# A change to a kernel

A Trainium2 kernel in raw Bass. Each change is traced through the code before it is run; then its result is given, and at the end why.

## The inputs

From the reference program:

~~~python
kernel_name = 'mk_cond_resid_d2_seqx_r2_6278c0'
_drawn_inputs = setup_inputs
def setup_inputs(seed: int=0):
    np.random.seed(seed)
    _w = jnp.asarray
    def _rec_inputs():
        import jax
        import jax.numpy as jnp
        _rk = jax.random.key(seed)
        x = -7.109e-05 + 0.9999 * jax.random.normal(jax.random.fold_in(_rk, 1), (32, 128, 2048), jnp.float32)
        _lenS = 128 - jax.random.randint(jax.random.fold_in(_rk, 7), (32,), 0, max(1, 128 // 4) + 1, jnp.int32)
        _lenS2 = 128 - jax.random.randint(jax.random.fold_in(_rk, 8), (32,), 0, max(1, 128 // 4) + 1, jnp.int32)
        itok_B_0_15 = jax.random.randint(jax.random.fold_in(_rk, 11), (32,), 0, 16, jnp.int32)
        itok_B_3_7 = jax.random.randint(jax.random.fold_in(_rk, 12), (32,), 3, 8, jnp.int32)
        return (x, itok_B_0_15, itok_B_3_7)
    x, itok_B_0_15, itok_B_3_7 = _rec_inputs()
    def _L0_cond_setup():
        import jax, jax.numpy as jnp
        import numpy as np
        B, C, T = (64, 128, 2048)
        S, D = (16, 128)
        key = jax.random.key(seed)
        k1, k2, k3 = jax.random.split(key, 3)
        x = jax.random.normal(k1, (B, C, T), dtype=jnp.float32)
        condition = jax.random.randint(k2, (B,), 0, S, dtype=jnp.int64)
        bound = float(np.sqrt(6.0 / C))
        weights = jax.random.uniform(k3, (S, C, D), dtype=jnp.float32, minval=-bound, maxval=bound)
        return {'x': x, 'condition': condition, 'weights': weights}
    _L0_cond_all = _L0_cond_setup()
    _L0_cond_in = {k: v for k, v in _L0_cond_all.items() if k in ('weights',)}
    del _L0_cond_all
    def _L1_cond_setup():
        import jax, jax.numpy as jnp
        import numpy as np
        MAX_LORAS, OUT, IN = (8, 2048, 2048)
        B, S = (4, 1024)
        key = jax.random.key(seed)
        k1, k2, k3 = jax.random.split(key, 3)
        x = jax.random.normal(k1, (B, S, IN), dtype=jnp.float32)
        weight = jax.random.normal(k2, (MAX_LORAS, OUT, IN), dtype=jnp.float32) * 0.02
        adapter_ids = jax.random.randint(k3, (B,), 0, MAX_LORAS, dtype=jnp.int32)
        return {'x': x, 'weight': weight, 'adapter_ids': adapter_ids}
    _L1_cond_all = _L1_cond_setup()
    _L1_cond_in = {k: v for k, v in _L1_cond_all.items() if k in ('weight',)}
    del _L1_cond_all
    return {'x': x, 'itok_B_0_15': itok_B_0_15, 'itok_B_3_7': itok_B_3_7, 'L0_cond_weights': _L0_cond_in['weights'], 'L1_cond_weight': _L1_cond_in['weight']}
def setup_inputs(seed=0):
    import zlib
    import numpy as np
    out = dict(_drawn_inputs(seed))
    spreads = {}
    factors = {}
    for name, (base, spread) in spreads.items():
        noise = np.random.default_rng([zlib.crc32(name.encode()), seed]).standard_normal(out[name].shape)
        drawn = base * np.exp(spread * noise) if base else spread * noise
        out[name] = jnp.asarray(drawn.astype(out[name].dtype))
    for name, factor in factors.items():
        out[name] = (out[name] * factor).astype(out[name].dtype)
    return out
~~~

## The kernel

This version passes the check below. Lines that stand in the diff are not repeated here, as marked.

~~~python
from contextlib import ExitStack
import concourse.bass as bass
from concourse import mybir
F32 = mybir.dt.float32
F32R = mybir.dt.float32r
I32 = mybir.dt.int32
ALU = mybir.AluOpType
COPY = mybir.ActivationFunctionType.Copy
AX_X = mybir.AxisListType.X
ds = bass.ds
P = 128
B = 32
T = 2048
NC = 512
CHUNKS = T // NC
STEPS = CHUNKS * B
KB = T // P
SQ = 32
QUAD = P // SQ
# ... lines 20 to 27 stand in the diff
DMA = 16
def build(nc, x, cond, adapter, w0, w1, out):
    ctx = ExitStack()
    with ctx:
        def sb(name, shape, dt=F32):
            return ctx.enter_context(nc.sbuf_tensor(name, shape, dt))
        def ps(name, shape):
# ... lines 35 to 75 stand in the diff
        sort_mm = sem("sort_mm")
        group_tables = sem("group_tables")
        step_tables = sem("step_tables")
        w_loaded = [sem(f"w_loaded{s}") for s in range(2)]
        w_diag = sem("w_diag")
        w_half_turned = sem("w_half_turned")
# ... lines 82 to 98 stand in the diff
            return eng.value_load(tab[row:row + 1, ds(t, 1)], min_val=0, max_val=most)
        def of_group(eng, row, q, most):
            return eng.value_load(group_tab[row:row + 1, ds(q, 1)], min_val=0, max_val=most)
        def count_groups(eng):
            return by_step(eng, GROUP, STEPS - 1, MAXQ - 1) + 1
# ... lines 104 to 110 stand in the diff
                row = of_group(sp, ROW, q, rows.shape[0] - NC)
                chunk = rows[ds(row, NC), :].rearrange("(a p) i -> p a i", p=SQ)
                for m in range(PIECES):
# ... lines 114 to 120 stand in the diff
            sp.wait_ge(step_tables, 1)
            with sp.Fori(1, count_groups(sp)) as q:
# ... lines 123 to 195 stand in the diff
                        act.wait_ge(w_half_turned, m + 1)
                    else:
                        act.wait_ge(w_turned, m + 3)
# ... lines 199 to 252 stand in the diff
        def _(dve):
            done = [0]
            def link(instruction):
                done[0] += 1
                instruction.then_inc(sort_step, 1)
# ... lines 258 to 264 stand in the diff
            done[0] += 2
# ... lines 266 to 276 stand in the diff
            dve.wait_ge(ids_loaded, 2 * DMA)
            link(nc.vector.scalar_tensor_tensor(
# ... lines 279 to 285 stand in the diff
            nc.vector.tensor_scalar(not_before, key_row, col("key"), None, ALU.is_ge).then_inc(sort_step, 1)
            done[0] += 3
            dve.wait_ge(sort_step, done[0])
            nc.vector.tensor_scalar(before_group, key_row, col("group_key"), None, ALU.is_lt).then_inc(sort_step, 1)
            nc.vector.reduce_sum(col("rank"), before, AX_X).then_inc(sort_step, 1)
            done[0] += 2
            dve.wait_ge(sort_step, done[0])
            link(nc.vector.reduce_sum(col("start"), before_group, AX_X))
# ... lines 294 to 303 stand in the diff
                                                in1=col("row"), op0=ALU.mult, op1=ALU.add))
# ... lines 305 to 340 stand in the diff
                    at = m * KP * NC + h * HALF
                    dve.wait_ge(w_rounded, 2 * m + h + 1)
                    last = nc.vector.tensor_tensor(w_low[:, at:at + HALF], w_turn[:, h * HALF:(h + 1) * HALF],
# ... lines 344 to 369 stand in the diff
            pe.wait_ge(sort_step, RANKED)
            nc.tensor.matmul(group_ps, not_before, col("first"), start=True, stop=True).then_inc(sort_mm, 1)
            pe.wait_ge(sort_step, GROUPED)
# ... lines 373 to 418 stand in the diff
def kernel(**inputs):
    import numpy as np
    import concourse.bacc as bacc
    from concourse.bass_utils import run_bass_kernel_spmd
    nc = bacc.Bacc("TRN2", target_bir_lowering=False, num_devices=1, dynamic_dma_scratch_size=1024)
    arrays, args = {}, []
    for name in _INS:
        a = np.ascontiguousarray(inputs[name])
        arrays[f"in_{name}"] = a
        args.append(nc.dram_tensor(f"in_{name}", a.shape, mybir.dt.from_np(a.dtype), kind="ExternalInput").ap())
    args.append(nc.dram_tensor("out", (B, P, T), F32, kind="ExternalOutput").ap())
    build(nc, *args)
    r = run_bass_kernel_spmd(nc, [arrays], core_ids=[0])
    return r.results[0]["out"]
~~~

## The check

Each version is built for the chip and then run in the instruction-level simulator with its race detector on. The run must end, and the outputs must be finite and agree with the reference within bounds. A version can fail by a data race, a semaphore race, a deadlock, NaN or inf, wrong values, a read of memory that it has not written, or a refusal by the build. The simulator fills memory that was never written with NaN and refuses most reads of bytes that still belong to an earlier tile.

## Change 1, to the kernel above

~~~diff
--- before.py
+++ after.py
@@ -20,8 +20,8 @@
 PIECES = 4
 KP = KB // PIECES
 PF = SQ * KP
+XF = T // QUAD
 OA = NC // SQ
-TURN = 6
 WBUF = KB * NC
 HALF = KP * NC // 2
 MAXQ = 32
@@ -35,41 +35,43 @@
             return ctx.enter_context(nc.psum_tensor(name, shape, F32))
         def sem(name):
             return ctx.enter_context(nc.semaphore(name))
-        y_dram = nc.dram_tensor("y_scratch", (B, P, T), F32, kind="Internal").ap()
         w_high = sb("w_high", [P, 2 * WBUF], F32R)
         w_low = sb("w_low", [P, 2 * WBUF], F32R)
         w_nat = [sb(f"w_nat{s}", [P, OA * PF]) for s in range(2)]
         w_turn = sb("w_turn", [P, KP * NC])
-        y_high = [sb(f"y_high{s}", [P, KB * P], F32R) for s in range(2)]
-        y_low = [sb(f"y_low{s}", [P, KB * P], F32R) for s in range(2)]
-        seq = [sb(f"seq{s}", [P, T]) for s in range(2)]
-        y_raw = sb("y_raw", [P, KB * P])
-        ring = [*seq, y_raw]
-        a0 = [sb(f"a0_{s}", [P, P]) for s in range(2)]
+        x_nat = sb("x_nat", [P, QUAD * XF])
+        x_turn = sb("x_turn", [P, KB * P])
+        x_high = [sb(f"x_high{s}", [P, KB * P], F32R) for s in range(2)]
+        x_low = [sb(f"x_low{s}", [P, KB * P], F32R) for s in range(2)]
+        z_raw = sb("z_raw", [P, NC])
+        z_high = sb("z_high", [P, NC], F32R)
+        z_low = sb("z_low", [P, NC], F32R)
+        a_full = sb("a_full", [P, P])
+        a_high = sb("a_high", [P, P], F32R)
+        a_low = sb("a_low", [P, P], F32R)
         out_sb = [sb(f"out_sb{s}", [P, NC]) for s in range(2)]
-        ident_zero = sb("ident_zero", [P, (2 * CHUNKS - 1) * P])
-        ident = ident_zero[:, (CHUNKS - 1) * P:CHUNKS * P]
+        ident = sb("ident", [P, P])
         chunk_seq, counting, key_row, not_before, at_step, own, before, before_group, hot = (
-            y_raw[:, i * P:(i + 1) * P] for i in range(9))
+            x_turn[:, i * P:(i + 1) * P] for i in range(9))
         by_group = hot[:, 0:2 * MAXQ]
         part_i = sb("part_i", [P, 1], I32)
         seq_i = sb("seq_i", [P, 1], I32)
         quad_i = sb("quad_i", [P, 1], I32)
         ids_row = sb("ids_row", [P, B], I32)
-        cond_i = sb("cond_i", [B, 1], I32)
-        cols = sb("cols", [P, 16])
+        cond_i = sb("cond_i", [P, 1], I32)
+        cols = sb("cols", [P, 15])
         COLS = ["seq", "cond", "result", "group", "first_row", "first_eye", "one",
-                "quad", "key", "group_key", "rank", "start", "first", "row", "eye", "group2"]
+                "quad", "key", "group_key", "rank", "start", "first", "row", "next_group"]
         def col(first, last=None):
             return cols[:, COLS.index(first):COLS.index(last or first) + 1]
         SEQ, COND, RESULT, GROUP = range(4)
-        step_tab = sb("step_tab", [4, STEPS], I32)
-        buffer_tab = sb("buffer_tab", [4, STEPS], I32)
-        ROW, EYE, FREE = range(3)
+        step_tab = sb("step_tab", [4, STEPS + 2], I32)
+        buffer_tab = sb("buffer_tab", [4, STEPS + 2], I32)
+        ROW, EYE, FIRST = range(3)
         group_tab = sb("group_tab", [3, 2 * MAXQ + 2], I32)
-        y_ps = ps("y_ps", [P, KB * P])
-        out_ps = [ps(f"out_ps{s}", [P, NC]) for s in range(2)]
-        group_ps, group_tab_ps, step_ps = out_ps[1][:, 0:1], out_ps[1][0:3, P:P + 2 * MAXQ], out_ps[0][0:4, 0:STEPS]
+        z_ps = [ps(f"z_ps{s}", [P, NC]) for s in range(2)]
+        out_ps = ps("out_ps", [P, NC])
+        group_ps, group_tab_ps, step_ps = z_ps[1][:, 0:1], z_ps[1][0:3, P:P + 2 * MAXQ], z_ps[0][0:4, 0:STEPS]
         ids_loaded = sem("ids_loaded")
         consts_made = sem("consts_made")
         sort_step = sem("sort_step")
@@ -82,17 +84,19 @@
         w_turned = sem("w_turned")
         w_rounded = sem("w_rounded")
         w_ready = sem("w_ready")
-        seq_loaded = [sem(f"seq_loaded{s}") for s in range(2)]
-        y_loaded = [sem(f"y_loaded{r}") for r in range(3)]
-        a_loaded = [sem(f"a_loaded{s}") for s in range(2)]
+        x_loaded = sem("x_loaded")
+        x_turned = sem("x_turned")
+        x_high_made = sem("x_high_made")
+        x_split = sem("x_split")
+        a_loaded = sem("a_loaded")
         a_ready = sem("a_ready")
-        y_made = sem("y_made")
-        y_high_made = sem("y_high_made")
-        y_raw_made = sem("y_raw_made")
-        y_split = sem("y_split")
-        y_stored = sem("y_stored")
+        a_high_made = sem("a_high_made")
+        a_split = sem("a_split")
         gemm_done = sem("gemm_done")
-        out_free = sem("out_free")
+        z_copied = sem("z_copied")
+        z_split = sem("z_split")
+        out_made = sem("out_made")
+        out_copied = sem("out_copied")
         out_stored = [sem(f"out_stored{s}") for s in range(2)]
         block = ctx.enter_context(nc.Block())
         def by_step(eng, row, t, most, tab=step_tab):
@@ -104,7 +108,7 @@
         @block.sync
         def _(sp):
             sp.dma_start(ids_row[:], adapter.partition_broadcast(P)).then_inc(ids_loaded, DMA)
-            sp.dma_start(cond_i[:], cond.rearrange("(b o) -> b o", o=1)).then_inc(ids_loaded, DMA)
+            sp.dma_start(cond_i[:], bass.AP(cond.tensor, 0, [[0, CHUNKS], [1, B], [1, 1]])).then_inc(ids_loaded, DMA)
             sp.wait_ge(group_tables, 1)
             rows = w1.rearrange("e o i -> (e o) i")
             def load_group(q):
@@ -114,7 +118,7 @@
                     s = m % 2
                     sp.wait_ge(w_turned, q * PIECES + m + 1)
                     for b in range(QUAD):
-                        i0 = (m * QUAD + b) * PF
+                        i0 = b * (T // QUAD) + m * PF
                         sp.dma_start(w_nat[s][b * SQ:(b + 1) * SQ, :].rearrange("p (a f) -> p a f", f=PF),
                                      chunk[:, :, i0:i0 + PF]).then_inc(w_loaded[s], DMA)
             load_group(0)
@@ -123,73 +127,85 @@
                 load_group(q)
         @block.gpsimd
         def _(pool):
-            nc.gpsimd.memset(ident_zero[:], 0.0).then_inc(consts_made, 1)
+            nc.gpsimd.memset(ident[:], 0.0).then_inc(consts_made, 1)
             nc.gpsimd.iota(chunk_seq.rearrange("p (c b) -> p c b", b=B), [[256, CHUNKS], [1, B]], channel_multiplier=0,
                            allow_small_or_imprecise_dtypes=True).then_inc(consts_made, 1)
             nc.gpsimd.iota(counting, [[1, P]], channel_multiplier=0,
                            allow_small_or_imprecise_dtypes=True).then_inc(consts_made, 1)
             nc.gpsimd.iota(part_i[:], [[0, 1]], channel_multiplier=1).then_inc(consts_made, 1)
             pool.wait_ge(consts_made, 1)
-            nc.gpsimd.affine_select(out=ident, in_=ident, compare_op=ALU.not_equal, fill=1.0, base=0,
+            nc.gpsimd.affine_select(out=ident[:], in_=ident[:], compare_op=ALU.not_equal, fill=1.0, base=0,
                                     pattern=[[-1, P]], channel_multiplier=1).then_inc(consts_made, 1)
             pool.wait_ge(consts_made, 5)
-            def first_weights(p, s):
-                pool.wait_ge(a_loaded[s], (p + 1) * DMA)
-                nc.gpsimd.tensor_tensor(a0[s][:], a0[s][:], ident, ALU.add).then_inc(a_ready, 1)
-            def low_part(t, s, raw):
-                pool.wait_ge(y_high_made, t + 1)
-                nc.gpsimd.tensor_tensor(y_low[s][:], raw, y_high[s][:], ALU.subtract).then_inc(y_split, 1)
-            def low_part_0(t, s):
-                pool.wait_ge(y_raw_made, t + 1)
-                low_part(t, s, y_raw[:])
-            first_weights(0, 0)
-            with pool.Fori(0, B // 2 - 1) as p:
-                first_weights(p, 1)
-                low_part_0(2 * p, 0)
-                first_weights(p + 1, 0)
-                low_part_0(2 * p + 1, 1)
-            first_weights(B // 2 - 1, 1)
-            low_part_0(B - 2, 0)
-            low_part_0(B - 1, 1)
-            with pool.Fori(0, (STEPS - B) // TURN) as k:
-                for d in range(TURN):
-                    low_part(k * TURN + (B + d), d % 2, ring[d % 3][:])
+            def x_rest(t, s):
+                pool.wait_ge(x_high_made, t + 1)
+                nc.gpsimd.tensor_tensor(x_low[s][:], x_turn[:], x_high[s][:], ALU.subtract).then_inc(x_split, 1)
+            def z_rest(t):
+                pool.wait_ge(z_copied, 2 * t + 2)
+                nc.gpsimd.tensor_tensor(z_low[:], z_raw[:], z_high[:], ALU.subtract).then_inc(z_split, 1)
+            def a_parts(t):
+                pool.wait_ge(a_loaded, (t + 1) * DMA)
+                nc.gpsimd.tensor_tensor(a_full[:], a_full[:], ident[:], ALU.add).then_inc(a_ready, 1)
+                pool.wait_ge(a_high_made, t + 1)
+                nc.gpsimd.tensor_tensor(a_low[:], a_full[:], a_high[:], ALU.subtract).then_inc(a_split, 1)
+            x_rest(0, 0)
+            x_rest(1, 1)
+            a_parts(0)
+            with pool.Fori(0, STEPS // 2 - 1) as p:
+                for s in (1, 0):
+                    t = 2 * p + (2 - s)
+                    z_rest(t - 1)
+                    x_rest(t + 1, 1 - s)
+                    a_parts(t)
+            z_rest(STEPS - 2)
+            a_parts(STEPS - 1)
+            z_rest(STEPS - 1)
         @block.scalar
         def _(act):
-            act.sem_inc(out_free, 2)
-            def load_x(p, s):
-                b = by_step(act, SEQ, 2 * p + s, B - 1)
-                c = by_step(act, COND, 2 * p + s, w0.shape[0] - 1)
-                act.dma_start(seq[s][:], x[ds(b, 1), :, :].rearrange("o c t -> (o c) t")).then_inc(seq_loaded[s], DMA)
-                act.dma_start(a0[s][:], w0[ds(c, 1), :, :].rearrange("o c d -> (o c) d")).then_inc(a_loaded[s], DMA)
-            def load_y(t, r):
+            act.sem_inc(out_copied, 1)
+            def load_x(t):
                 b = by_step(act, SEQ, t, B - 1)
-                act.dma_start(ring[r][:], y_dram[ds(b, 1), :, :].rearrange("o p n -> (o p) n")).then_inc(y_loaded[r], DMA)
-            def take_y(t, s, first=False):
-                act.wait_ge(y_made, t + 1)
-                if not first:
-                    act.wait_ge(gemm_done, t)
-                nc.scalar.activation(y_high[s][:], y_ps[:], COPY).then_inc(y_high_made, 1)
-                if not first:
-                    act.wait_ge(y_stored, t * DMA)
-                    act.wait_ge(y_split, t)
-                nc.scalar.activation(y_raw[:], y_ps[:], COPY).then_inc(y_raw_made, 1)
-                b = by_step(act, SEQ, t, B - 1)
-                act.wait_ge(y_raw_made, t + 1)
-                act.dma_start(y_dram[ds(b, 1), :, :].rearrange("o p n -> (o p) n"), y_raw[:]).then_inc(y_stored, DMA)
-            def take_result(p, s, first=False):
-                t = 2 * p + s
+                for j in range(QUAD):
+                    act.dma_start(x_nat[j * SQ:(j + 1) * SQ, :].rearrange("p (a f) -> p a f", a=QUAD),
+                                  x[ds(b, 1), :, j * XF:(j + 1) * XF].rearrange("o (a p) f -> p (o a) f", p=SQ))\
+                        .then_inc(x_loaded, DMA)
+            def load_a(t):
+                c = by_step(act, COND, t, w0.shape[0] - 1)
+                act.dma_start(a_full[:], w0[ds(c, 1), :, :].rearrange("o c d -> (o c) d")).then_inc(a_loaded, DMA)
+            def take_x(t, s):
+                act.wait_ge(x_turned, t + 1)
+                nc.scalar.activation(x_high[s][:], x_turn[:], COPY).then_inc(x_high_made, 1)
+            def take_z(t, s):
+                act.wait_ge(gemm_done, t + 2)
+                nc.scalar.activation(z_raw[:], z_ps[s][:], COPY).then_inc(z_copied, 1)
+                nc.scalar.activation(z_high[:], z_ps[s][:], COPY).then_inc(z_copied, 1)
+            def take_out(t, s, stored):
                 at = by_step(act, RESULT, t, B * P * T - NC)
-                if not first:
-                    act.wait_ge(out_stored[s], p * DMA)
-                act.wait_ge(gemm_done, t + 2)
-                nc.scalar.activation(out_sb[s][:], out_ps[s][:], COPY).then_inc(out_free, 1)
-                act.wait_ge(out_free, t + 3)
+                if stored is not None:
+                    act.wait_ge(out_stored[s], stored * DMA)
+                act.wait_ge(out_made, t + 1)
+                nc.scalar.activation(out_sb[s][:], out_ps[:], COPY).then_inc(out_copied, 1)
+                act.wait_ge(out_copied, t + 2)
                 act.dma_start(bass.AP(out.tensor, at, [[T, P], [1, NC]]), out_sb[s][:]).then_inc(out_stored[s], DMA)
+            def take_a(t):
+                act.wait_ge(a_ready, t + 1)
+                nc.scalar.activation(a_high[:], a_full[:], COPY).then_inc(a_high_made, 1)
+            def beside(t, s, stored, more=True):
+                take_z(t - 1, 1 - s)
+                act.wait_ge(a_split, t)
+                load_a(t)
+                if more:
+                    take_x(t + 1, 1 - s)
+                    load_x(t + 2)
+                take_out(t - 1, 1 - s, stored)
+                take_a(t)
+            act.wait_ge(consts_made, 5)
+            nc.scalar.activation(out_sb[0][:, 0:1], ident[:, 0:1], COPY)
             act.wait_ge(step_tables, 1)
-            load_x(0, 0)
-            act.wait_ge(w_loaded[0], QUAD * DMA)
-            load_x(0, 1)
+            load_x(0)
+            load_a(0)
+            take_x(0, 0)
+            load_x(1)
             for m in range(PIECES):
                 for h in range(2):
                     if h == 0:
@@ -199,54 +215,17 @@
                     at = m * KP * NC + h * HALF
                     nc.scalar.activation(w_high[:, at:at + HALF], w_turn[:, h * HALF:(h + 1) * HALF], COPY)\
                         .then_inc(w_rounded, 1)
-                if m == 0:
-                    act.wait_ge(y_made, 1)
-                    load_x(1, 0)
-                    take_y(0, 0, first=True)
-            act.wait_ge(y_made, 2)
-            load_x(1, 1)
-            take_y(1, 1)
-            take_result(0, 0, first=True)
-            act.wait_ge(y_made, 3)
-            load_x(2, 0)
-            take_y(2, 0)
-            take_result(0, 1, first=True)
-            with act.Fori(1, B // 2 - 2) as p:
-                act.wait_ge(y_made, 2 * p + 2)
-                load_x(p + 1, 1)
-                take_y(2 * p + 1, 1)
-                take_result(p, 0)
-                act.wait_ge(y_made, 2 * p + 3)
-                load_x(p + 2, 0)
-                take_y(2 * p + 2, 0)
-                take_result(p, 1)
-            p = B // 2 - 2
-            act.wait_ge(y_made, B - 2)
-            load_x(p + 1, 1)
-            take_y(B - 3, 1)
-            take_result(p, 0)
-            for t in (B - 3, B - 2):
-                act.wait_ge(y_made, t + 2)
-                load_y(t + 3, (t + 3) % B)
-                take_y(t + 1, (t + 1) % 2)
-                take_result(t // 2, t % 2)
-            act.wait_ge(y_stored, B * DMA)
-            def later_step(k, d, load=True):
-                t = k * TURN + (B + d)
-                act.wait_ge(y_loaded[d % 3], (k * (TURN // 3) + (d // 3 + 1)) * DMA)
-                act.wait_ge(gemm_done, t)
-                nc.scalar.activation(y_high[d % 2][:], ring[d % 3][:], COPY).then_inc(y_high_made, 1)
-                if load:
-                    act.wait_ge(y_split, t)
-                    load_y(t + 2, (d + 2) % 3)
-                take_result(k * (TURN // 2) + (B + d - 1) // 2, (d + 1) % 2)
-            turns = (STEPS - B) // TURN
-            with act.Fori(0, turns - 1) as k:
-                for d in range(TURN):
-                    later_step(k, d)
-            for d in range(TURN):
-                later_step(turns - 1, d, load=d < TURN - 2)
-            take_result(STEPS // 2 - 1, 1)
+            take_x(1, 1)
+            load_x(2)
+            take_a(0)
+            beside(1, 1, None)
+            beside(2, 0, None)
+            with act.Fori(1, STEPS // 2 - 1) as p:
+                beside(2 * p + 1, 1, p)
+                beside(2 * p + 2, 0, p)
+            beside(STEPS - 1, 1, STEPS // 2 - 1, more=False)
+            take_z(STEPS - 1, 1)
+            take_out(STEPS - 1, 1, STEPS // 2 - 1)
             for s in range(2):
                 act.wait_ge(out_stored[s], STEPS // 2 * DMA)
         @block.vector
@@ -258,7 +237,8 @@
                 dve.wait_ge(sort_step, done[0])
             dve.sem_inc(w_turned, 2)
             nc.vector.memset(cols[:], 0.0).then_inc(sort_step, 1)
-            done[0] = 1
+            nc.vector.memset(step_tab[:], 0).then_inc(sort_step, 1)
+            done[0] = 2
             dve.wait_ge(consts_made, 5)
             nc.vector.tensor_scalar(seq_i[:], part_i[:], B - 1, None, ALU.bitwise_and).then_inc(sort_step, 1)
             nc.vector.tensor_scalar(quad_i[:], part_i[:], P - B, None, ALU.bitwise_and).then_inc(sort_step, 1)
@@ -266,11 +246,9 @@
             dve.wait_ge(sort_step, done[0])
             nc.vector.tensor_copy(col("seq"), seq_i[:]).then_inc(sort_step, 1)
             nc.vector.tensor_copy(col("quad"), quad_i[:]).then_inc(sort_step, 1)
-            nc.vector.tensor_scalar(col("eye"), quad_i[:], -float(P // B), float((CHUNKS - 1) * P), ALU.mult,
-                                    ALU.add).then_inc(sort_step, 1)
             nc.vector.tensor_scalar(col("result"), quad_i[:], float(NC // B), None, ALU.mult).then_inc(sort_step, 1)
             nc.vector.memset(col("one"), 1.0).then_inc(sort_step, 1)
-            done[0] += 5
+            done[0] += 4
             dve.wait_ge(sort_step, done[0])
             link(nc.vector.scalar_tensor_tensor(out=col("result"), in0=col("seq"), scalar=float(P * T),
                                                 in1=col("result"), op0=ALU.mult, op1=ALU.add))
@@ -279,7 +257,7 @@
                 out=key_row.rearrange("p (c b) -> p c b", b=B),
                 in0=ids_row[:].unsqueeze(1).to_broadcast([P, CHUNKS, B]), scalar=float(B),
                 in1=chunk_seq.rearrange("p (c b) -> p c b", b=B), op0=ALU.mult, op1=ALU.add))
-            link(nc.vector.tensor_tensor(own, key_row, ident, ALU.mult))
+            link(nc.vector.tensor_tensor(own, key_row, ident[:], ALU.mult))
             link(nc.vector.reduce_sum(col("key"), own, AX_X))
             nc.vector.tensor_scalar(before, key_row, col("key"), None, ALU.is_lt).then_inc(sort_step, 1)
             nc.vector.tensor_tensor(col("group_key"), col("key"), col("seq"), ALU.subtract).then_inc(sort_step, 1)
@@ -294,10 +272,10 @@
             link(nc.vector.tensor_tensor(col("first"), col("rank"), col("start"), ALU.is_equal))
             assert done[0] == RANKED
             nc.vector.tensor_scalar(at_step, counting, col("rank"), None, ALU.is_equal).then_inc(sort_step, 1)
-            nc.vector.tensor_copy(col("cond")[0:B, :], cond_i[:]).then_inc(sort_step, 1)
+            nc.vector.tensor_copy(col("cond"), cond_i[:]).then_inc(sort_step, 1)
             nc.vector.tensor_scalar(col("row"), col("quad"), -float(T // B * 256 // B - NC // B), None,
                                     ALU.mult).then_inc(sort_step, 1)
-            nc.vector.tensor_tensor(col("first_eye"), col("eye"), col("first"), ALU.mult).then_inc(sort_step, 1)
+            nc.vector.tensor_tensor(col("first_eye"), col("quad"), col("first"), ALU.mult).then_inc(sort_step, 1)
             done[0] += 4
             dve.wait_ge(sort_step, done[0])
             link(nc.vector.scalar_tensor_tensor(out=col("row"), in0=col("group_key"), scalar=float(T // B),
@@ -305,36 +283,42 @@
             nc.vector.tensor_tensor(col("first_row"), col("row"), col("first"), ALU.mult).then_inc(sort_step, 1)
             dve.wait_ge(sort_mm, 1)
             nc.vector.tensor_scalar(col("group"), group_ps, -1.0, None, ALU.add).then_inc(sort_step, 1)
-            nc.vector.tensor_scalar(col("group2"), group_ps, 1.0, None, ALU.add).then_inc(sort_step, 1)
+            nc.vector.tensor_copy(col("next_group"), group_ps).then_inc(sort_step, 1)
             done[0] += 3
             dve.wait_ge(sort_step, done[0])
             nc.vector.tensor_scalar(by_group[:, 0:MAXQ], counting[:, 0:MAXQ], col("group"), None,
                                     ALU.is_equal).then_inc(sort_step, 1)
-            nc.vector.tensor_scalar(by_group[:, MAXQ:], counting[:, 0:MAXQ], col("group2"), None,
+            nc.vector.tensor_scalar(by_group[:, MAXQ:], counting[:, 0:MAXQ], col("next_group"), None,
                                     ALU.is_ge).then_inc(sort_step, 1)
             done[0] += 2
             assert done[0] == GROUPED
             dve.wait_ge(sort_mm, 2)
             nc.vector.tensor_copy(group_tab[:, 0:2 * MAXQ], group_tab_ps).then_inc(group_tables, 1)
             dve.wait_ge(sort_mm, 3)
-            link(nc.vector.tensor_copy(step_tab[:], step_ps))
+            link(nc.vector.tensor_copy(step_tab[:, 0:STEPS], step_ps))
             nc.vector.tensor_scalar(buffer_tab[:], step_tab[:], 1, WBUF.bit_length() - 1, ALU.bitwise_and,
                                     ALU.logical_shift_left).then_inc(step_tables, 1)
-            def add_identity(q, m, eye):
-                s = m % 2
-                dve.wait_ge(w_loaded[s], (q * 2 + m // 2 + 1) * (QUAD * DMA))
-                squares = bass.AP(w_nat[s], 0, [[OA * PF, P], [KP * PF, QUAD], [PF + SQ, KP], [1, SQ]])
-                one = ident_zero[:, ds(eye + m * P, P)]
-                one = one.rearrange("p (b c) -> p b c", c=SQ).unsqueeze(2).to_broadcast([P, QUAD, KP, SQ])
+            def add_identity(n, m, eye):
+                squares = bass.AP(w_nat[m % 2], m * KP * PF, [[OA * PF, P], [PF + SQ, KP], [1, SQ]])
+                one = ident[:, ds(eye, SQ)].unsqueeze(1).to_broadcast([P, KP, SQ])
                 nc.vector.tensor_tensor(squares, squares, one, ALU.add).then_inc(w_diag, 1)
-                dve.wait_ge(w_diag, q * PIECES + m + 1)
+                dve.wait_ge(w_diag, n + 1)
             def turn(m, r0, r1):
-                nat = w_nat[m % 2][:].rearrange("p (a c r) -> p r a c", r=KP, c=SQ)
+                nat = w_nat[m % 2][:].rearrange("p (a r c) -> p r a c", r=KP, c=SQ)
                 turned = w_turn[:].rearrange("p (r a c) -> p r a c", r=KP, c=SQ)
                 return nc.vector.transpose(turned[:, r0:r1], nat[:, r0:r1])
-            eye = of_group(dve, EYE, 0, (CHUNKS - 1) * P)
+            def turn_x(t):
+                dve.wait_ge(x_loaded, t * (QUAD * DMA) + QUAD * DMA)
+                if not (isinstance(t, int) and t == 0):
+                    dve.wait_ge(x_split, t)
+                nc.vector.transpose(x_turn[:].rearrange("p (k a c) -> p k a c", a=QUAD, c=SQ),
+                                    x_nat[:].rearrange("p (a k c) -> p k a c", a=QUAD, c=SQ))\
+                    .then_inc(x_turned, 1)
+            eye = of_group(dve, EYE, 0, P - SQ)
+            turn_x(0)
             for m in range(PIECES):
-                add_identity(0, m, eye)
+                dve.wait_ge(w_loaded[m % 2], (m // 2 + 1) * (QUAD * DMA))
+                add_identity(m, m, eye)
                 turn(m, 0, KP // 2).then_inc(w_half_turned, 1)
                 turn(m, KP // 2, KP).then_inc(w_turned, 1)
                 for h in range(2):
@@ -344,26 +328,40 @@
                                                    w_high[:, at:at + HALF], ALU.subtract)
                 last.then_inc(w_ready, 1)
                 dve.wait_ge(w_ready, m + 1)
-            def prepare(q, buf, eye):
-                for m in range(PIECES):
+            turn_x(1)
+            def prepare(q, buf, eye, pieces):
+                for m in pieces:
                     n = q * PIECES + m
                     at = buf * WBUF + m * KP * NC
                     high = w_high[:, at:at + KP * NC]
                     low = w_low[:, at:at + KP * NC]
-                    add_identity(q, m, eye)
+                    dve.wait_ge(w_loaded[m % 2], (q * 2 + m // 2 + 1) * (QUAD * DMA))
+                    add_identity(n, m, eye)
                     turn(m, 0, KP).then_inc(w_turned, 1)
                     dve.wait_ge(w_turned, n + 3)
                     nc.vector.tensor_copy(high, w_turn[:]).then_inc(w_rounded, 1)
                     dve.wait_ge(w_rounded, n + PIECES + 1)
                     nc.vector.tensor_tensor(low, w_turn[:], high, ALU.subtract).then_inc(w_ready, 1)
                     dve.wait_ge(w_ready, n + 1)
-            prepare(1, 1, of_group(dve, EYE, 1, (CHUNKS - 1) * P))
-            with dve.Fori(2, count_groups(dve), 2) as q:
-                eyes = [of_group(dve, EYE, q + buf, (CHUNKS - 1) * P) for buf in range(2)]
-                frees = [of_group(dve, FREE, q + (MAXQ + buf), STEPS) for buf in range(2)]
-                for buf in range(2):
-                    dve.wait_ge(gemm_done, frees[buf] + 1)
-                    prepare(q + buf, buf, eyes[buf])
+            def turn_ahead(start, end):
+                with dve.If(end > start):
+                    with dve.Fori(start, end) as t:
+                        turn_x(t + 2)
+            def beside(q, buf, first=False):
+                eye = of_group(dve, EYE, q + 1, P - SQ)
+                start = of_group(dve, FIRST, q + MAXQ, STEPS - 1)
+                if not first:
+                    dve.wait_ge(gemm_done, start + 1)
+                prepare(q + 1, buf, eye, range(0, PIECES // 2))
+                turn_x(start + 2)
+                prepare(q + 1, buf, eye, range(PIECES // 2, PIECES))
+                turn_ahead(start + 1, of_group(dve, FIRST, q + (MAXQ + 1), STEPS - 1))
+            beside(0, 1, first=True)
+            with dve.Fori(1, count_groups(dve) - 1, 2) as q:
+                beside(q, 0)
+                beside(q + 1, 1)
+            last_start = of_group(dve, FIRST, count_groups(dve) + (MAXQ - 1), STEPS - 1)
+            turn_ahead(last_start, STEPS - 1)
         @block.tensor
         def _(pe):
             pe.sem_inc(gemm_done, 1)
@@ -373,46 +371,41 @@
             nc.tensor.matmul(group_tab_ps, col("first_row", "one"), by_group, start=True, stop=True).then_inc(sort_mm, 1)
             nc.tensor.matmul(step_ps, col("seq", "group"), at_step, start=True, stop=True).then_inc(sort_mm, 1)
             pe.wait_ge(step_tables, 1)
-            def first_layer(p, s, first=False):
-                t = 2 * p + s
-                pe.wait_ge(seq_loaded[s], (p + 1) * DMA)
-                pe.wait_ge(a_ready, t + 1)
-                if not first:
-                    pe.wait_ge(y_raw_made, t)
-                blocks = seq[s][:].rearrange("c (m j r) -> c m r j", m=PIECES, r=KP)
-                for k in range(KB):
-                    last = nc.tensor.matmul(y_ps[:, k * P:(k + 1) * P], blocks[:, k // KP, k % KP, :], a0[s][:],
-                                            start=True, stop=True)
-                last.then_inc(y_made, 1)
-            def gemm(t, s):
+            def high_passes(t, s):
                 q = by_step(pe, GROUP, t, MAXQ - 1)
                 at = by_step(pe, GROUP, t, WBUF, buffer_tab)
-                pe.wait_ge(y_high_made, t + 1)
-                pe.wait_ge(out_free, t + 1)
+                pe.wait_ge(x_high_made, t + 1)
                 for k in range(KB):
                     if k % KP == 0:
                         pe.wait_ge(w_ready, q * PIECES + (k // KP + 1))
-                    ys = y_high[s][:, k * P:(k + 1) * P]
-                    nc.tensor.matmul(out_ps[s][:], ys, w_high[:, ds(at + k * NC, NC)], start=(k == 0), stop=False)
-                    nc.tensor.matmul(out_ps[s][:], ys, w_low[:, ds(at + k * NC, NC)], start=False, stop=False)
-                pe.wait_ge(y_split, t + 1)
+                    xs = x_high[s][:, k * P:(k + 1) * P]
+                    nc.tensor.matmul(z_ps[s][:], xs, w_high[:, ds(at + k * NC, NC)], start=(k == 0), stop=False)
+                    nc.tensor.matmul(z_ps[s][:], xs, w_low[:, ds(at + k * NC, NC)], start=False, stop=False)
+                return at
+            def low_pass(t, s, at):
+                pe.wait_ge(x_split, t + 1)
                 for k in range(KB):
-                    ys = y_low[s][:, k * P:(k + 1) * P]
-                    last = nc.tensor.matmul(out_ps[s][:], ys, w_high[:, ds(at + k * NC, NC)],
+                    xs = x_low[s][:, k * P:(k + 1) * P]
+                    last = nc.tensor.matmul(z_ps[s][:], xs, w_high[:, ds(at + k * NC, NC)],
                                             start=False, stop=(k == KB - 1))
                 last.then_inc(gemm_done, 1)
-            first_layer(0, 0, first=True)
-            with pe.Fori(0, B // 2 - 1) as p:
-                first_layer(p, 1)
-                gemm(2 * p, 0)
-                first_layer(p + 1, 0)
-                gemm(2 * p + 1, 1)
-            first_layer(B // 2 - 1, 1)
-            gemm(B - 2, 0)
-            gemm(B - 1, 1)
-            with pe.Fori(B // 2, STEPS // 2) as p:
-                gemm(2 * p, 0)
-                gemm(2 * p + 1, 1)
+            def by_a(t):
+                pe.wait_ge(z_split, t + 1)
+                pe.wait_ge(a_split, t + 1)
+                pe.wait_ge(out_copied, t + 1)
+                nc.tensor.matmul(out_ps[:], a_high[:], z_high[:], start=True, stop=False)
+                nc.tensor.matmul(out_ps[:], a_high[:], z_low[:], start=False, stop=False)
+                nc.tensor.matmul(out_ps[:], a_low[:], z_high[:], start=False, stop=True).then_inc(out_made, 1)
+            def step(t, s):
+                at = high_passes(t, s)
+                by_a(t - 1)
+                low_pass(t, s, at)
+            low_pass(0, 0, high_passes(0, 0))
+            with nc.Fori(0, STEPS // 2 - 1, engines=(mybir.EngineType.PE,), hint_back_edge=True) as p:
+                step(2 * p + 1, 1)
+                step(2 * p + 2, 0)
+            step(STEPS - 1, 1)
+            by_a(STEPS - 1)
 RANKED = 19
 GROUPED = 29
 _INS = ["x", "itok_B_0_15", "itok_B_3_7", "L0_cond_weights", "L1_cond_weight"]
~~~

### Trace

1. Hunks in order.
- Constants: `XF = T // QUAD` (512) enters and `TURN` leaves.
- Buffers: `y_*`, `seq`, `ring`, `a0`, `ident_zero` go; `x_nat`, `x_turn`, `x_high/x_low`, `z_raw/z_high/z_low`, `a_full/a_high/a_low`, `ident` [P,P] enter. `cols` has 15 columns, `cond_i` [P,1], the step tables 130 columns. PSUM is two `z_ps` and one `out_ps`.
- Semaphores: `x_*`, `a_*`, `z_*`, `out_*` replace `y_*`.
- Sync: `cond_i` comes from a repeated source; `i0 = b * (T // QUAD) + m * PF`.
- Pool: `x_rest`, `z_rest`, `a_parts`.
- Scalar: `load_x`, `take_x`, `take_z`, `take_out`, `take_a`, `beside`, and one early activation.
- Vector: sort counts, `FIRST`, `add_identity`, `turn`, `turn_x`, nested `turn_ahead`.
- PE: W multiplies first, A second.

2. Space. Per partition, in KiB: weights 64+64+16+8, x 8+8+16+16, z 6, a 1.5, out 4, ident 0.5, total 212, plus about 1.5 of small tables. The replaced set was 64+64+16+8+16+16+16+8+1+4+3.5 = 216.5 plus small tables, so usage falls. PSUM needs three banks instead of six.

3. Are the sort counts still right? Two memsets 2, two bit ops 4, four more 8, result 9, key_row 10, own 11, key 12, three more 15, two more 17, start 18, first 19 = `RANKED`. Then 23, row 24, three more 27, two more 29 = `GROUPED`. Fifteen names fill fifteen columns. The `step_tab` memset is waited on before its later copy.

4. What does `FIRST` hold? `next_group` is group+1, and `counting >= next_group` summed over steps gives, at column j, the steps with group < j, the first step of group j. `first_eye` is quad = chunk*32, within `P - SQ` = 96. Group count is 4 chunks times the distinct adapters, so it is even. With 20: `beside(0,1)` prepares 1, then q = 1,3,..17 prepares 2..19. Each buffer equals group parity, matching `buffer_tab`.

5. Does x layout match w layout? `x_nat[j*32+p, a*512+k*32+c]` holds x[a*32+p, j*512+k*32+c]. The 32x32 block transpose puts it at partition j*32+c, column k*128+a*32+p: time t = j*512+k*32+c, channel a*32+p. For w, partition b*32+p, column a*128+r*32+c holds W[a*32+p, b*512+m*128+r*32+c]; turned, partition b*32+c, block k = 4m+r. Both contract over the same t.

6. Identity. The nonzero needs chunk = b, a = 4m+r, c = p. The `squares` offset m*KP*PF starts at a = 4m and steps PF+SQ, moving a and r together; `ident[:, ds(eye, SQ)]` is one only at partition chunk*32+c. That agrees. A's identity is added by Pool. `matmul(out_ps, a_high, z_high)` gives A'z, and the two linear layers act on different axes, so they commute. The dropped low*low product is small.

7. `cond_i`: all 128 rows now feed `step_tab`, and the source repeats the 32 ids four times. The source is [4,32,1] against a [128,1] destination, with equal counts and order. A source may repeat, as the Trainium skill states for DMA. Whether the builder compares shapes is not settled by any line; this stays a residual risk.

8. Is x scratch reused safely? The sort operands lie in `x_turn`. `turn_x(0)` comes after the vector waits on `sort_mm` 1, 2, 3, so PE has read `not_before`, `by_group` and `at_step`. Pool's iotas are behind `consts_made` 5.

9. x ring. `turn_x(t)` waits `x_loaded` 64(t+1) and `x_split` t, so Scalar and Pool have read x(t-1). `load_x(t+2)` follows `take_x(t+1)`, which waits `x_turned` t+2, so `x_nat` is free and only one load's four DMAs count at a time. `x_high` slot for t+1 is rewritten after `take_z(t-1)`, which waits `gemm_done` t+1, meaning step t-1 ended (initial 1). Pool's `x_low` write follows `z_rest(t-1)`. Closed.

10. The last trips overshoot: `turn_ahead(last_start, STEPS - 1)` turns up to 128. Is there a load 128? `beside(126)` runs `load_x(128)`; column 128 of `step_tab` is the memset zero, so sequence 0 is read. `x_split` reaches 128 from `x_rest(127)`. The extra turn finishes and nothing uses it. If the last group has one step, `dve.If(end > start)` skips 127 to 127 and step 128 was already turned.

11. z and out. In `beside(t)`, `take_z(t-1)` overwrites `z_raw`/`z_high`; `take_out(t-2)` earlier waited `out_made` t-1, hence `by_a(t-2)` ended, hence `z_split` t-1. `z_low` follows that through `z_copied` 2t. PE's step t restarts `z_ps[t%2]` after `by_a(t-2)` in step t-1, whose `z_split` wait implies both PSUM copies. `by_a` sits between passes but in another bank, so its start flag clears nothing of z; the Trainium skill's PSUM page limits that clear to one bank's written quadrants.

12. a. `load_a(t)` waits `a_split` t, so Scalar and Pool are done with `a_full`. `take_a(t)` follows `take_out(t-1)`, so `by_a(t-1)` has read `a_high`/`a_low`; Pool's `a_low` waits `a_high_made` t+1. `out_stored` counts: at p=1, `take_out(2,0,1)` waits 16 after the step 0 store; the end waits 1024 = 64 stores. These agree.

13. The early activation writes `out_sb[0]` with no increment; does `take_out(0)` race it? Scalar is strict FIFO per the Trainium skill, and before `take_out(0)` Scalar waits `a_split` 1, which depends on its own later `take_a(0)`. So it has finished.

14. Weight reuse. `beside(q)` waits `gemm_done` start+1, so step start-1, the last of group q-1, is done before that buffer is rewritten. `w_rounded` after the first eight counts n+5 = `n + PIECES + 1`. `w_turned` n+3 after turn n matches Sync's n+1 for a load two later.

15. Deadlock? With s = group start, the vector engine has turned through s+1 when it waits for step s-1; that step needs x(s-1) and ready weights only. Between halves, `turn_x(s+2)` needs `load_x(s+2)` in Scalar's `beside(s)`, which needs step s-1 and `take_x(s+1)`, already turned, and `x_rest(s+1)`, behind `z_rest(s-1)`. None needs group q+1. For a middle single-step group the same holds. Pool's `a_parts(t)` waits on `take_a(t)`, behind `by_a(t-1)`, whose `z_rest(t-1)` came earlier in Pool. At the end: `z_rest(126)`, `a_parts(127)`, `z_rest(127)`, then `by_a(127)`. No cycle appears.

16. Startup: `take_x(0)` gets `turn_x(0)` before the weight pieces; `turn_x(1)` follows them and Scalar's `take_x(1,1)` follows its rounding loop. Pool's `x_rest(0)` satisfies `x_split` 1.

17. Weighing: no ordering, count or layout fault was found. The riskiest access is the `x_turn` overwrite by turns run ahead, closed by `dve.wait_ge(x_split, t)`. What remains is builder acceptance of the reshaped `cond` DMA and of dynamic loops nested under `dve.If`. The forecast is a pass.

Verdict before the run: it passes the check (chance of passing: 80 in 100).

### Result

The version passed the check.

## Why change 1 passed

A near version failed with a data race:

~~~text
RaceCondition: Single-core race (core 0)
WRITE(ident) without proper synchronization with prior op READ(ident) which is Activation instruction #1, but this WRITE is only synchronized with Activation instructions through #0.
Prior Instruction I-349 : ACT Activation wait:S[consts_made]>=1 out=[dt.float32@out_sb0_set:[[512, 128], [1, 1]]] in=[dt.float32@ident_set:[[128, 128], [1, 1]], 0, 1, 0] func=ActivationFunctionType.Copy 
[cut]
~~~

From that version to this one (the hunks that bear on the fault; 10 others are left out):

~~~diff
--- before.py
+++ after.py
@@ -138,6 +137,4 @@
             nc.gpsimd.affine_select(out=ident[:], in_=ident[:], compare_op=ALU.not_equal, fill=1.0, base=0,
                                     pattern=[[-1, P]], channel_multiplier=1).then_inc(consts_made, 1)
-            nc.gpsimd.iota(place_tab[:].rearrange("p (n s) -> p n s", s=2), [[0, STEPS // 2 + 1], [T, 2]],
-                           channel_multiplier=0).then_inc(consts_made, 1)
             pool.wait_ge(consts_made, 5)
             def x_rest(t, s):
@@ -196,21 +191,20 @@
                 act.wait_ge(a_ready, t + 1)
                 nc.scalar.activation(a_high[:], a_full[:], COPY).then_inc(a_high_made, 1)
-            def beside(t, s, stored, load=True, more=True):
+            def beside(t, s, stored, more=True):
                 take_z(t - 1, 1 - s)
+                act.wait_ge(a_split, t)
+                load_a(t)
                 if more:
                     take_x(t + 1, 1 - s)
-                act.wait_ge(a_split, t)
-                load_a(t)
-                if load:
-                    load_x(t + 3, 1 - s)
+                    load_x(t + 2)
                 take_out(t - 1, 1 - s, stored)
                 take_a(t)
-            act.wait_ge(consts_made, 1)
+            act.wait_ge(consts_made, 5)
             nc.scalar.activation(out_sb[0][:, 0:1], ident[:, 0:1], COPY)
             act.wait_ge(step_tables, 1)
-            load_x(0, 0, first=True)
-            load_x(1, 1)
+            load_x(0)
+            load_a(0)
             take_x(0, 0)
-            load_a(0)
+            load_x(1)
             for m in range(PIECES):
                 for h in range(2):
~~~

The riskiest line is Scalar's early `nc.scalar.activation(out_sb[0][:, 0:1], ident[:, 0:1], COPY)`. Pool writes `ident` twice, by `memset` and then in place by `affine_select`, and Pool waits for no Scalar semaphore before the second write.

The near version had `act.wait_ge(consts_made, 1)`, which one increment can meet. The read could then overlap the `affine_select`. Its message names the read, I-349, which carries `wait:S[consts_made]>=1`, and a later WRITE of `ident` synchronized with Activation only through #0. The message does not print the writer; likely it is the `affine_select`.

This version waits `act.wait_ge(consts_made, 5)`. The printed increments are `memset`, three `iota` and `affine_select`: exactly five. The value 5 therefore needs the `affine_select` complete, and no later line writes `ident`. The near version's sixth increment, the `place_tab` iota, is gone, but it came after the `affine_select`; the count of 5 proves the `affine_select` in this version.

The deciding rule comes from the code's counts and the message: a reader must wait for the last write, because nothing on Pool waits for the reader. The other reuse is ordered too, for example `x_turn` by `dve.wait_ge(x_split, t)`.

On a chip. No chip run of this version is shown, and a pass in the simulator leaves that open.

The trace in hindsight. The forecast was right. No step's conclusion is false, but one clause in step 15 is: step s-1 does not need "x(s-1) and ready weights only", because `step` runs `by_a(t - 1)` before `low_pass`, so its `gemm_done` also waits for `z_split` and `a_split` of step s-2 and `out_copied` of step s-3. Those waits need no turn beyond s+1, so the deadlock conclusion stands. The verdict rested on steps 8 to 16, whose recounted semaphore values hold. Step 13 is the gap: it asks only about the write to `out_sb[0]` and does not test the read of `ident` in the same instruction, which is where the near version failed. Step 8 mentions `consts_made` 5 only for the sort scratch. Step 17 picks `x_turn` as the riskiest access; that one is closed as stated.

The pass settles step 7's doubt and step 17's about `dve.If` for this build and simulator: the `[4,32,1]` source was accepted, and so were the nested loops. No step rested on a left-out line.

To carry over. When an added instruction reads a constant that another engine builds in several writes, recount the semaphore's increments and check that the wait's value requires the last of those writes; check the operand read as well as the one written.
